# A change to a kernel

A Trainium2 kernel in raw Bass. Each change is traced through the code before it is run; then its result is given, and at the end why.

## The inputs

From the reference program:

~~~python
kernel_name = 'mk_cond_seq_d2_seqx_r4_13ce27'
~~~

The reference program's inputs, by name, type and shape:

~~~text
x: float32 [16, 256, 256]
cond_1024: float32 [16, 256]
mask_BxSxSx11_ik0: int32 [16, 256, 256, 11]
L0_cond_W_self: float32 [256, 512]
L0_cond_b_self: float32 [256]
L0_cond_w_bias: float32 [11]
L0_cond_b_bias: float32 []
L0_cond_Wq: float32 [2, 256, 256]
L0_cond_bq: float32 [2, 256]
L0_cond_Wk: float32 [2, 256, 256]
L0_cond_bk: float32 [2, 256]
L0_cond_Wout: float32 [2, 16, 16, 256]
L0_cond_bout: float32 [2, 256]
L1_cond_mat_qkv_w: float32 [768, 256]
L1_cond_q_bias: float32 [256]
L1_cond_v_bias: float32 [256]
L1_cond_scale_mul: float32 [1, 16, 1, 1]
L1_cond_proj_w: float32 [256, 256]
L1_cond_proj_b: float32 [256]
L1_cond_ada_w: float32 [1536, 256]
L1_cond_ada_b: float32 [1536]
L1_cond_fc1_w: float32 [1024, 256]
L1_cond_fc1_b: float32 [1024]
L1_cond_fc2_w: float32 [256, 1024]
L1_cond_fc2_b: float32 [256]
~~~

## The kernel

This version passes the check below. Parts that the changes do not touch are left out, as marked.

~~~python
from contextlib import ExitStack
import concourse.bass as bass
from concourse import mybir
from concourse.alu_op_type import AluOpType as ALU
F32 = mybir.dt.float32
BF16 = mybir.dt.bfloat16
F32R = mybir.dt.float32r
I32 = mybir.dt.int32
ACT = mybir.ActivationFunctionType
AX_X = mybir.AxisListType.X
P = 128
B, N, F = 16, 256, 256
T = N // P
C2 = F // P
H, HD = 16, 16
HT = P // HD
M, L = 20, 11
G4 = 4 * M
DFF = 1024
NEG = -9000000000000000.0
LN_EPS = 1e-06
NORM_EPS2 = 1e-24
MAX_SCALE_MUL = 4.605170185988092
SEED = 1597463007.0
SLOT = 16
NSLOT = 6
KROWS = NSLOT * SLOT
HH = T * 2 * H
E2 = T * 2 * M
Q_PARTS = (0, 0, 0, 1, 1, 2)
K_PARTS = (0, 1, 2, 0, 1, 0)
def ge(eng, sem, value):
    if not isinstance(value, int) or value > 0:
        eng.wait_ge(sem, value)
def turns(turn, eng, stages, first=0, last=B):
    def peeled(i):
        turn(*(i - back if 0 <= i - back < B else None for back in range(stages)), i % 2)
# ... lines 38 to 44 left out
def loads(b, par):
    return (b - par) * 8 + 16
def following(f):
    return None if f is None or (isinstance(f, int) and f == B - 1) else f + 1
def build(nc, t):
    with ExitStack() as top:
        def alloc(scope, name, shape, dt=F32):
            return scope.enter_context(nc.sbuf_tensor(name, shape, dt))
        def sems(scope, *names):
            return [scope.enter_context(nc.semaphore(n)) for n in names]
        ps = top.enter_context(nc.psum_tensor("ps", [P, 8, 512], F32))
        x_res = alloc(top, "x_res", [P, B * T, F])
        ident = alloc(top, "ident", [P, P])
        ident_b = alloc(top, "ident_b", [P, P], BF16)
        ones = alloc(top, "ones", [P, P])
# ... lines 60 to 72 left out
        b_v = alloc(top, "b_v", [P, C2])
        b_proj = alloc(top, "b_proj", [P, C2])
        b_fc1 = alloc(top, "b_fc1", [P, DFF // P])
        b_fc2 = alloc(top, "b_fc2", [P, C2])
        head_scale = alloc(top, "head_scale", [P, H])
        place_offset = alloc(top, "place_offset", [HT, 2])
        late_weights, = sems(top, "late_weights")
        LATE = 9 * 16
        early = top.enter_context(ExitStack())
        stats = alloc(early, "stats", [P, T, 6])
        mean_var = alloc(early, "mean_var", [P, T, 2])
        var_eps = alloc(early, "var_eps", [P, T])
        rstd = alloc(early, "rstd", [P, T])
# ... lines 86 to 99 left out
        ones_b = alloc(early, "ones_b", [P, H * N * 2 // P], BF16)
        ada_in, = sems(top, "ada_in")
        xT_in, adj_in = (sems(top, f"{n}_even", f"{n}_odd") for n in ("xT_in", "adj_in"))
        with ExitStack() as graph:
# ... lines 104 to 110 left out
            b_label = alloc(graph, "b_label", [P, 1])
            q_cond = alloc(graph, "q_cond", [P, C2, B])
            k_all = alloc(graph, "k_all", [P, 2 * C2, B * M])
            v_all = alloc(graph, "v_all", [P, 2 * C2, B * M])
            b_ada = alloc(graph, "b_ada", [P, 6 * C2])
            silu = alloc(graph, "silu", [P, C2, B])
            xT = alloc(graph, "xT", [P, 2, C2, N])
            adj = alloc(graph, "adj", [P, 2, T * 2 * M * L], I32)
            with ExitStack() as setup:
                w_c = alloc(setup, "w_c", [P, C2, F])
                w_k = alloc(setup, "w_k", [P, 2, C2, F])
                w_o = alloc(setup, "w_o", [P, 2, C2, F])
                b_k = alloc(setup, "b_k", [P, 2, C2])
# ... lines 124 to 140 left out
                def _(sp):
                    sp.dma_start(condT[:], t["condT"].rearrange("(k p) b -> p k b", p=P)).then_inc(first_in, 16)
                    sp.dma_start(w_c[:], t["w_selfT"][F:2 * F, :].rearrange("(k p) n -> p k n", p=P)).then_inc(first_in, 16)
                    sp.dma_start(w_x[:], t["w_selfT"][0:F, :].rearrange("(k p) n -> p k n", p=P)).then_inc(first_in, 16)
                    for k in range(C2):
                        sp.dma_start(x20[:, k, :].rearrange("p (b m) -> p b m", m=M),
                                     t["xT"][k * P:(k + 1) * P, :].rearrange("p (b n) -> p b n", b=B)[:, :, 0:M]
                                     ).then_inc(first_in, 16)
                    sp.dma_start(w_k[:], t["w_kT"].rearrange("d (k p) n -> p d k n", p=P)).then_inc(kv_in, 16)
                    sp.dma_start(w_o[:], t["w_oT"].rearrange("d (k p) n -> p d k n", p=P)).then_inc(kv_in, 16)
                    sp.dma_start(w_q[:], t["w_qT"].rearrange("d (k p) n -> p d k n", p=P)).then_inc(kv_in, 16)
                    sp.dma_start(w_ada[:], t["w_adaT"].rearrange("(k p) n -> p k n", p=P)).then_inc(ada_in, 16)
                    sp.dma_start(xT[:, 0], t["xT"][:, 0:N].rearrange("(k p) n -> p k n", p=P)).then_inc(xT_in[0], 16)
                    sp.dma_start(adj[:, 0].rearrange("p (t e) -> p t e", t=T),
                                 t["adj"][0:N, :].rearrange("(t p) e -> p t e", p=P)).then_inc(adj_in[0], 16)
                    for dst, src in ((w_qkv, t["w_qkvT"]), (w_proj, t["w_projT"]), (w_fc1, t["w_fc1T"]),
                                     (w_fc2, t["w_fc2T"])):
                        sp.dma_start(dst[:], src.rearrange("(k p) n -> p k n", p=P)).then_inc(late_weights, 16)
                    for dst, src in ((b_v, t["b_v"]), (b_proj, t["b_proj"]), (b_fc1, t["b_fc1"]), (b_fc2, t["b_fc2"])):
                        sp.dma_start(dst[:], src).then_inc(late_weights, 16)
                    sp.wait_ge(kv_in, 48)
                    sp.wait_ge(small_in, 13 * 16)
                @block.gpsimd
                def _(pool):
                    nc.gpsimd.memset(ident[:], 0.0).then_inc(chain, 1)
                    nc.gpsimd.memset(head_of_row[:], 1.0).then_inc(chain, 1)
                    nc.gpsimd.memset(ones[:], 1.0).then_inc(consts_set, 1)
                    nc.gpsimd.memset(neg_half[:], -0.5).then_inc(consts_set, 1)
                    nc.gpsimd.memset(ln_eps[:], LN_EPS).then_inc(consts_set, 1)
                    nc.gpsimd.memset(zero[:], 0.0).then_inc(consts_set, 1)
                    nc.gpsimd.memset(ones_b[:], 1.0).then_inc(chain, 1)
                    nc.gpsimd.memset(three_halves[:], 1.5).then_inc(chain, 1)
                    pool.wait_ge(chain, 4)
                    nc.gpsimd.affine_select(out=ident[:], in_=ident[:], compare_op=ALU.not_equal, fill=1.0, base=0,
                                            pattern=[[-1, P]], channel_multiplier=1).then_inc(consts_set, 1)
                    nc.gpsimd.affine_select(out=head_of_row[:], in_=head_of_row[:], compare_op=ALU.is_ge, fill=0.0,
                                            base=0, pattern=[[-HD, HT]], channel_multiplier=1).then_inc(chain, 1)
                    pool.wait_ge(chain, 5)
                    nc.gpsimd.affine_select(out=head_of_row[:], in_=head_of_row[:], compare_op=ALU.is_ge, fill=0.0,
                                            base=HD - 1, pattern=[[HD, HT]], channel_multiplier=-1).then_inc(consts_set, 1)
                    pool.wait_ge(consts_set, 6)
                    nc.gpsimd.tensor_copy(ident_b[:], ident[:]).then_inc(consts_set, 1)
                    nc.gpsimd.tensor_scalar(row_head[:], head_of_row[:], 1.0 / 3.0, 0.0, ALU.mult, ALU.add).then_inc(consts_set, 1)
                @block.scalar
                def _(act):
                    for dst, src in ((b_self, t["b_self"]), (b_ada, t["b_ada"])):
                        act.dma_start(dst[:], src).then_inc(small_in, 16)
                    for dst, src in ((b_k, t["b_k"]), (b_q, t["b_q"]), (b_out, t["b_out"])):
                        act.dma_start(dst[:], src).then_inc(small_in, 16)
                    act.dma_start(w_label[:], t["w_label"].partition_broadcast(P)).then_inc(small_in, 16)
                    act.dma_start(b_label[:], t["b_label"].partition_broadcast(P)).then_inc(small_in, 16)
                    act.dma_start(scale_in[:], t["scale_mul"].partition_broadcast(P)).then_inc(small_in, 16)
                    act.dma_start(bias_qk[:, 0:F], t["b_qkv_q"].partition_broadcast(P)).then_inc(small_in, 16)
                    for e in range(2):
                        for i in range(2):
                            act.dma_start(place_offset[e::2, i:i + 1], t["scale_mul"][8 * e + 4 * i:8 * e + 4 * i + 4].unsqueeze(1)
                                          ).then_inc(small_in, 16)
                    act.wait_ge(first_in, 80)
                    nc.scalar.activation(exp_neg[:], condT[:], ACT.Exp, scale=-1.0).then_inc(exp_made, 1)
                    act.wait_ge(small_in, 13 * 16)
                    act.wait_ge(clamped, 1)
                    nc.scalar.activation(head_scale[:], scale_in[:], ACT.Exp).then_inc(exp_made, 1)
                    act.wait_ge(place_clamped, 1)
                    nc.scalar.activation(place_offset[:], place_offset[:], ACT.Exp).then_inc(place_exp, 1)
                    for c in range(2 * C2):
                        act.wait_ge(kv_mm, 2 * c + 1)
                        nc.scalar.activation(k_all[:, c, :], ps[:, 4, 0:B * M], ACT.Identity,
                                             bias=b_k[:, c // C2, c % C2:c % C2 + 1]).then_inc(kv_out, 1)
                        act.wait_ge(kv_mm, 2 * c + 2)
                        nc.scalar.activation(v_all[:, c, :], ps[:, 5, 0:B * M], ACT.Copy).then_inc(kv_out, 1)
                @block.vector
                def _(dve):
                    nc.vector.memset(bias_qk[:, F:2 * F], 0.0).then_inc(late_weights, 16)
                    dve.wait_ge(small_in, 13 * 16)
                    nc.vector.tensor_scalar(scale_in[:], scale_in[:], MAX_SCALE_MUL, None, ALU.min).then_inc(clamped, 1)
                    nc.vector.tensor_scalar(b_q[:], b_q[:], float(HD) ** -0.5, None, ALU.mult).then_inc(clamped, 1)
                    nc.vector.tensor_tensor(b_out_sum[:], b_out[:, 0, :], b_out[:, 1, :], ALU.add).then_inc(clamped, 1)
                    nc.vector.tensor_scalar(place_offset[:], place_offset[:], MAX_SCALE_MUL, None, ALU.min).then_inc(place_clamped, 1)
                    dve.wait_ge(exp_made, 1)
                    nc.vector.tensor_scalar(sig[:], exp_neg[:], 1.0, None, ALU.add).then_inc(sig_made, 1)
                    dve.wait_ge(sig_made, 1)
                    nc.vector.reciprocal(sig[:], sig[:]).then_inc(sig_made, 1)
                    dve.wait_ge(sig_made, 2)
                    nc.vector.tensor_tensor(silu[:], condT[:], sig[:], ALU.mult).then_inc(silu_made, 1)
                    dve.wait_ge(cond_mm, 1)
                    nc.vector.tensor_copy(q_cond[:], ps[:, 0, 0:C2 * B].rearrange("p (k b) -> p k b", b=B)).then_inc(cond_out, 1)
                    dve.wait_ge(sum20_mm, 1)
                    nc.vector.tensor_scalar(nz20[:], ps[:, 1, 0:B * M], 0.0, None, ALU.not_equal).then_inc(nz_made, 1)
                    dve.wait_ge(nz_made, 1)
                    dve.wait_ge(cond_out, 1)
                    for k in range(C2):
                        nc.vector.tensor_tensor(cond20[:, k, :].rearrange("p (b m) -> p b m", m=M),
                                                nz20[:].rearrange("p (b m) -> p b m", m=M),
                                                q_cond[:, k, :].unsqueeze(2).broadcast_to([P, B, M]), ALU.mult).then_inc(cond20_made, 1)
                    dve.wait_ge(cond20_made, C2)
                    dve.wait_ge(feat20_mm, 1)
                    for k in range(C2):
                        nc.vector.scalar_tensor_tensor(out=feat20[:, k, :], in0=ps[:, 2 + k, 0:B * M], scalar=b_self[:, k:k + 1],
                                                       in1=cond20[:, k, :], op0=ALU.add, op1=ALU.add).then_inc(feat20_made, 1)
                    dve.wait_ge(place_exp, 1)
                    nc.vector.tensor_scalar(place_offset[:], place_offset[:], -2.0 / 3.0, None, ALU.mult).then_inc(place_exp, 1)
                @block.tensor
                def _(pe):
                    pe.wait_ge(first_in, 80)
                    for f in range(C2):
                        for k in range(C2):
                            mm = nc.tensor.matmul(ps[:, 0, f * B:(f + 1) * B], w_c[:, k, f * P:(f + 1) * P], condT[:, k, :],
                                                  start=(k == 0), stop=(k == C2 - 1))
                    mm.then_inc(cond_mm, 1)
                    pe.wait_ge(consts_set, 7)
                    for k in range(C2):
                        mm = nc.tensor.matmul(ps[:, 1, 0:B * M], ones[:], x20[:, k, :], start=(k == 0), stop=(k == C2 - 1))
                    mm.then_inc(sum20_mm, 1)
                    for f in range(C2):
                        for k in range(C2):
                            mm = nc.tensor.matmul(ps[:, 2 + f, 0:B * M], w_x[:, k, f * P:(f + 1) * P], x20[:, k, :],
                                                  start=(k == 0), stop=(k == C2 - 1))
                    mm.then_inc(feat20_mm, 1)
                    pe.wait_ge(kv_in, 48)
                    pe.wait_ge(feat20_made, C2)
                    for c in range(2 * C2):
                        d, f = c // C2, c % C2
                        for bank, w in ((4, w_k), (5, w_o)):
                            ge(pe, kv_out, 2 * c + bank - 5)
                            for k in range(C2):
                                mm = nc.tensor.matmul(ps[:, bank, 0:B * M], w[:, d, k, f * P:(f + 1) * P], feat20[:, k, :],
                                                      start=(k == 0), stop=(k == C2 - 1))
                            mm.then_inc(kv_mm, 1)
            graph_buffers = allocate_graph(alloc, graph)
            g = dict(
                x_res=x_res, ident=ident, ones=ones, head_of_row=head_of_row, w_x=w_x, w_q=w_q, b_self=b_self, b_q=b_q,
                b_out_sum=b_out_sum, w_label=w_label, b_label=b_label, q_cond=q_cond, k_all=k_all, v_all=v_all, xT=xT, adj=adj, ada=ada,
                w_ada=w_ada, b_ada=b_ada, silu=silu, ada_in=ada_in, xT_in=xT_in, adj_in=adj_in, ident_b=ident_b, ones_b=ones_b,
                neg_half=neg_half, ln_eps=ln_eps, w_qkv=w_qkv, w_proj=w_proj, bias_qk=bias_qk, b_v=b_v, b_proj=b_proj,
                head_scale=head_scale, late_weights=late_weights, LATE=LATE, place_offset=place_offset, stats=stats,
                mean_var=mean_var, var_eps=var_eps, rstd=rstd, x_hat=x_hat, x1T=x1T, qk=qk, squares=squares, sum_sq=sum_sq,
                minus_half=minus_half, root=root, root_sq=root_sq, root_err=root_err, three_halves=three_halves,
# ... lines 278 to 280 left out
        stages(nc, top, early, attention, t, alloc, sems, ps, g, graph_buffers)
def halves(ps, bank):
    return ps[:, bank, :].rearrange("p (a n) -> p a n", a=2)
def allocate_graph(alloc, scope):
    x_in = alloc(scope, "x_in", [P, 2, T, F])
    weighted = alloc(scope, "weighted", [P, E2 * L])
    count = alloc(scope, "count", [P, E2])
    no_edge = alloc(scope, "no_edge", [P, E2])
    label_bias = alloc(scope, "label_bias", [P, E2])
    edge_bias = alloc(scope, "edge_bias", [P, 2, T, 2, M])
    nz = alloc(scope, "nz", [P, N])
    cond = alloc(scope, "cond", [P, C2, N])
    qT = alloc(scope, "qT", [P, 2, 2, C2, N])
    k_blocks = alloc(scope, "k_blocks", [P, 2, 2 * C2, HT, M])
    v_masked = alloc(scope, "v_masked", [P, 2 * C2, HT, M])
    v_blocks = alloc(scope, "v_blocks", [G4, 2, H // 2, 64])
    scores = alloc(scope, "scores", [P, 2, 2, T, H, M])
    row_max = alloc(scope, "row_max", [P, 2, T, H])
    total = alloc(scope, "row_sum", [P, 2, T, H])
    inverse = alloc(scope, "row_inverse", [P, 2, T, H])
    weightT = alloc(scope, "weightT", [G4, 2, T, 4, P])
    mixT = alloc(scope, "mixT", [P, C2, N])
    return (x_in, weighted, count, no_edge, label_bias, edge_bias, nz, cond, qT, k_blocks, v_masked, v_blocks, scores, row_max, total, inverse, weightT, mixT)
def norm_stats(nc, x_res, b, stats, stats_made):
    for tt in range(T):
        nc.vector.bn_stats(stats[:, tt, :], x_res[:, bass.ds(b * T + tt, 1), :].rearrange("p a f -> p (a f)")).then_inc(stats_made, 1)
def norm_moments(nc, stats, mean_var, mv_made):
    for tt in range(T):
        nc.vector.bn_aggr(mean_var[:, tt, :], stats[:, tt, :]).then_inc(mv_made, 1)
def norm_root(pool, nc, b, mean_var, g, var_eps, rstd, mv_made, eps_made, rstd_made):
    pool.wait_ge(mv_made, T * (b + 1))
    nc.gpsimd.tensor_tensor(var_eps[:], mean_var[:, :, 1], g["ln_eps"][:, 0:T], ALU.add).then_inc(eps_made, 1)
    pool.wait_ge(eps_made, b + 1)
    nc.gpsimd.tensor_tensor(rstd[:], var_eps[:], g["neg_half"][:, 0:T], ALU.pow).then_inc(rstd_made, 1)
def stages(nc, scope, early, attention, t, alloc, sems, ps, g, graph_buffers):
    x_res, ident, ones, head_of_row = g["x_res"], g["ident"], g["ones"], g["head_of_row"]
    w_x, w_q, b_self, b_q, b_out_sum = g["w_x"], g["w_q"], g["b_self"], g["b_q"], g["b_out_sum"]
    w_label, b_label, q_cond, k_all, v_all = g["w_label"], g["b_label"], g["q_cond"], g["k_all"], g["v_all"]
    xT, adj, xT_in, adj_in = g["xT"], g["adj"], g["xT_in"], g["adj_in"]
    ada, w_ada, b_ada, silu, ada_in = g["ada"], g["w_ada"], g["b_ada"], g["silu"], g["ada_in"]
    (x_in, weighted, count, no_edge, label_bias, edge_bias, nz, cond, qT, k_blocks, v_masked, v_blocks, scores, row_max, total, inverse, weightT, mixT) = graph_buffers
    ident_b, ones_b = g["ident_b"], g["ones_b"]
    w_qkv, w_proj, bias_qk = g["w_qkv"], g["w_proj"], g["bias_qk"]
    b_v, b_proj, head_scale = g["b_v"], g["b_proj"], g["head_scale"]
    place_offset, row_head, rest, parts = g["place_offset"], g["row_head"], g["rest"], g["parts"]
    stats, mean_var, var_eps, rstd, x_hat, x1T = g["stats"], g["mean_var"], g["var_eps"], g["rstd"], g["x_hat"], g["x1T"]
    qk, squares, sum_sq, minus_half, root = g["qk"], g["squares"], g["sum_sq"], g["minus_half"], g["root"]
    root_sq, root_err, three_halves = g["root_sq"], g["root_err"], g["three_halves"]
    qkn = squares
    x_arrived = sems(scope, "x_in_arrived_even", "x_in_arrived_odd")
    (sums_mm, nz_made, cond_made, feat_mm, feat_out, q_mm, q_out, kb_made, vm_made, vt_mm,
     vb_made, cnt_made, lab_w, lab_made, neg_made, edge_made, aff_mm, aff_out, edge_max, shifted, weight_exp,
     sum_made, rec_made, norm_made, wT_mm, wT_out, mix_mm, mixT_made, out_mm, x_made, ada_mm, ada_out) = sems(
        scope, "sums_mm", "nz_made_g", "cond_made", "feat_mm", "feat_out", "q_mm", "q_out",
        "kb_made", "vm_made", "vt_mm", "vb_made", "cnt_made", "lab_w", "lab_made", "neg_made", "edge_made",
        "aff_mm", "aff_out", "edge_max", "shifted", "weight_exp", "sum_made", "rec_made", "norm_made", "wT_mm", "wT_out",
        "mix_mm", "mixT_made", "out_mm", "x_made", "ada_mm", "ada_out")
    KP = (N + 2) // 3
    parts_dram = nc.dram_tensor("parts_dram", (2, HT, 3, HD, C2 * N), BF16, kind="Internal").ap()
    key_sums = alloc(attention, "key_sums", [P, C2 * KP])
# ... lines 341 to 358 left out
    DT = DFF // P
    PAIRS = B // 2
    TT = 2 * T
    W = 2 * N
    STEPS = PAIRS * DT
    LAG, FC1_BANKS, RAW, H_SLOTS = 2, 3, 3, 4
    LEAD = 2
    FC1, FC2_BANK, XT_BANK, OUT_BANK = (1, 4, 0), 2, 6, 5
    CHUNKS = 4
    FIRST_AT = (4, 6)
    OUT_AT = (2, 4)
    NORM_AT = 3
# ... lines 371 to 406 left out
    def half(x, h):
        return x[:, h * N:(h + 1) * N]
    def xt_bank(n, k):
        return XT_BANK + k if n else FC1[k]
    ADA_AT = (0, 1)
    MOMENTS_AT = (4, B - 1)
    def feat_at(b):
        return x_res[:, bass.ds(b * T, T), :]
    SLOTS = 10
    ROOT = 13
    ROOTS_ON_VECTOR = 2
    GROUPS = 8
    GROUPS_AT = ((), (0,), (1,), (2,), (3,), (4,), (5,), (6,), (7,), ())
    VALUES = (3, 4, 6, 9)
    QK_BANK, PV_BANK, SIDE, COLS = 2, 0, 5, 6
    ROW_BANKS = (4, 1)
    MAX_BANK = ROW_BANKS[1]
    def groups(b, s):
        return () if b is None else GROUPS_AT[s]
    def group_of(n):
        return n // 4, n // 2 % 2, n % 2
    @block.sync
    def _(sp):
        def graph_turn(f, b, c, par):
            if f is not None and not (isinstance(f, int) and f == 0):
                ge(sp, feat_mm, f - 1)
                sp.dma_start(xT[:, par], t["xT"][:, bass.ds(f * N, N)].rearrange("(k p) n -> p k n", p=P)).then_inc(xT_in[par], 16)
                ge(sp, lab_w, f - 1)
                ge(sp, cnt_made, f - 1)
                sp.dma_start(adj[:, par].rearrange("p (t e) -> p t e", t=T),
                             t["adj"][bass.ds(f * N, N), :].rearrange("(t p) e -> p t e", p=P)).then_inc(adj_in[par], 16)
            if b is not None:
                ge(sp, x_made, b - 1)
                sp.dma_start(x_in[:, 1 - par], t["x"][bass.ds(b * N, N), :].rearrange("(t p) f -> p t f", p=P)
                             ).then_inc(x_arrived[1 - par], 16)
        turns(graph_turn, sp, 3)
        def max_row(b, par, i):
            sp.wait_ge(m_out, 2 * b + i + 1)
            sp.dma_start(q_stack[KROWS:KROWS + 1, par, HT * i:HT * (i + 1)], neg_maxT[:, i, :]).then_inc(m_row_in[i], 16)
        def put_part(n, par, part, made):
            for w in range(2):
                sp.wait_ge(made, 2 * n + w + 1)
                sp.dma_start(parts_dram[w, :, part], parts[:, par, w, part]).then_inc(low_out if part == 2 else parts_out, 16)
        def rows(stack, par, at, n):
            return stack[at * SLOT:(at + n) * SLOT, par].rearrange("p (h c) n -> p h (c n)", c=C2)
        def whole(w, part, n):
            return parts_dram[w, :, part:part + n].rearrange("h a d x -> (a d) h x")
# ... lines 454 to 460 left out
        def get_low(n, par):
            sp.wait_ge(low_out, 2 * 16 * (n + 1))
            sp.dma_start(rows(q_stack, par, NSLOT - 1, 1), whole(0, 2, 1)).then_inc(stack_in, 16)
            sp.dma_start(rows(k_stack, par, 2, 1), whole(1, 2, 1)).then_inc(stack_in, 16)
# ... lines 465 to 483 left out
        turns(turn, sp, 4, first=1, last=B + 2)
# ... lines 485 to 488 left out
        for par in range(2):
# ... lines 490 to 493 left out
        def shift(b, par, d):
            pool.wait_ge(edge_max, 2 * b + d + 1)
            nc.gpsimd.tensor_tensor(scores[:, par, d], scores[:, par, d], row_max[:, d].unsqueeze(3).broadcast_to([P, T, H, M]),
                                    ALU.subtract).then_inc(shifted, 1)
        def normalise(b, par, d):
            pool.wait_ge(rec_made, 2 * b + d + 1)
            nc.gpsimd.tensor_tensor(scores[:, par, d], scores[:, par, d], inverse[:, d].unsqueeze(3).broadcast_to([P, T, H, M]),
                                    ALU.mult).then_inc(norm_made, 1)
        def graph_turn(f, b, c, par):
            if b is not None:
                shift(b, 1 - par, 0)
            if f is not None:
                ge(pool, aff_mm, 2 * (f - 1))
                for k in range(2 * C2):
                    nc.gpsimd.tensor_tensor(k_blocks[:, par, k], k_all[:, k, bass.ds(f * M, M)].unsqueeze(1).broadcast_to([P, HT, M]),
                                            own, ALU.mult).then_inc(kb_made, 1)
            if b is not None:
                shift(b, 1 - par, 1)
            if f is not None:
                ge(pool, vt_mm, 2 * f)
                for k in range(2 * C2):
                    nc.gpsimd.tensor_tensor(v_masked[:, k], v_all[:, k, bass.ds(f * M, M)].unsqueeze(1).broadcast_to([P, HT, M]),
                                            own, ALU.mult).then_inc(vm_made, 1)
            if isinstance(f, int) and f in MOMENTS_AT:
                norm_root(pool, nc, MOMENTS_AT.index(f), mean_var, g, var_eps, rstd, mv_made, eps_made, rstd_made)
            if b is not None:
                normalise(b, 1 - par, 0)
                normalise(b, 1 - par, 1)
        turns(graph_turn, pool, 3)
        def link(f, n, ins):
            ins.then_inc(root_step, 1)
            pool.wait_ge(root_step, f * ROOT + n)
# ... lines 526 to 539 left out
        def low_part(f, par, w):
            pool.wait_ge(mid_made, 2 * f + w + 1)
            nc.gpsimd.tensor_tensor(parts[:, par, w, 2, :], rest[:, w, :], parts[:, par, w, 1, :], ALU.subtract).then_inc(low_made, 1)
# ... lines 543 to 576 left out
        def ffn_root(n):
            pool.wait_ge(mv_made_f, TT * (n + 1))
            nc.gpsimd.tensor_tensor(var_eps_f[:], mean_var_f[:, :, 1], g["ln_eps"][:], ALU.add).then_inc(eps_made_f, 1)
            pool.wait_ge(eps_made_f, n + 1)
            nc.gpsimd.tensor_tensor(rstd_f[:], var_eps_f[:], g["neg_half"][:], ALU.pow).then_inc(rstd_made_f, 1)
# ... lines 582 to 609 left out
    def _(act):
        def exponentials(b, par, d):
            act.wait_ge(shifted, 2 * b + d + 1)
            nc.scalar.activation(scores[:, par, d], scores[:, par, d], ACT.Exp).then_inc(weight_exp, 1)
        def take_queries(f, par, d):
            act.wait_ge(q_mm, 2 * f + d + 1)
            for k in range(C2):
                nc.scalar.activation(qT[:, par, d, k, :], halves(ps, 2 + d)[:, k, :], ACT.Identity,
                                     bias=b_q[:, d, k:k + 1], scale=float(HD) ** -0.5).then_inc(q_out, 1)
        def take_weights(c, d):
            act.wait_ge(wT_mm, 2 * c + d + 1)
            ge(act, mix_mm, c)
            nc.scalar.activation(weightT[:, d], ps[0:G4, 6:8, :].rearrange("p t (c n) -> p t c n", c=4),
                                 ACT.Copy).then_inc(wT_out, 1)
        def take_values(b, par):
            act.wait_ge(vt_mm, 2 * b + 2)
            ge(act, mix_mm, b - 1)
            nc.scalar.activation(v_blocks[:, par], ps[0:G4, 0, :].rearrange("p (c v) -> p c v", v=64),
                                 ACT.Copy).then_inc(vb_made, 1)
        def graph_turn(f, b, c, par):
            if f is not None:
                act.wait_ge(nz_made, f + 1)
                ge(act, feat_out, f)
                for k in range(C2):
                    nc.scalar.activation(cond[:, k, :], nz[:], ACT.Identity, bias=b_self[:, k:k + 1],
                                         scale=q_cond[:, k, bass.ds(f, 1)]).then_inc(cond_made, 1)
            if c is not None:
                take_weights(c, 0)
                take_weights(c, 1)
            if f is not None:
                take_queries(f, par, 0)
            if b is not None:
                exponentials(b, 1 - par, 0)
                take_values(b, 1 - par)
                exponentials(b, 1 - par, 1)
            if f is not None:
                ge(act, aff_mm, 2 * (f - 1))
                take_queries(f, par, 1)
        turns(graph_turn, act, 3)
        def shift_scale(n, par, bank=SIDE):
            act.wait_ge(xt_mm, n + 1)
            ge(act, v_mm, n - 1)
            for k in range(C2):
                nc.scalar.activation(x1T[:, par, k, :], halves(ps, bank)[:, k, :], ACT.Identity,
                                     bias=ada[:, 4 * C2 + k, bass.ds(n, 1)],
                                     scale=ada[:, 2 * C2 + k, bass.ds(n, 1)]).then_inc(x1_out, 1)
        def square(f, tt):
            act.wait_ge(qk_out, T * f + tt + 1)
            ge(act, qkt_mm, 2 * f)
            nc.scalar.activation(squares[:, tt, :], qk[:, tt, :], ACT.Square).then_inc(sq_made, 1)
# ... lines 660 to 666 left out
        def take_maxima(b, i):
            act.wait_ge(m_mm, 2 * b + i + 1)
            ge(act, m_row_in[i], 16 * b)
            nc.scalar.activation(neg_maxT[:, i, :], ps[0:HT, MAX_BANK, 0:N // 2].bitcast(BF16), ACT.Identity,
                                 bias=place_offset[:, i:i + 1]).then_inc(m_out, 1)
        def probabilities(c, s):
            act.wait_ge(st_mm, 8 * c + s + 1)
            ge(act, pv_mm, 4 * c + s // 2 - 1)
            nc.scalar.activation(probsT[:, s % 4, :], ps[:, COLS:COLS + 2, :].rearrange("p a n -> p (a n)"),
                                 ACT.Exp).then_inc(exp_made, 1)
        def take_sums(c, i):
            act.wait_ge(pv_mm, 4 * c + 2 * i + 2)
            ge(act, otok_mm, c)
            nc.scalar.activation(o_sumsT[:, i, :], ps[:, PV_BANK, :], ACT.Copy).then_inc(os_out, 1)
        def add_bias_v(d):
            act.wait_ge(ot_mm, d + 1)
            ge(act, proj_mm, d)
            for k in range(C2):
                nc.scalar.activation(oT[:, k, :], halves(ps, SIDE)[:, k, :], ACT.Identity, bias=b_v[:, k:k + 1]).then_inc(ot_out, 1)
# ... lines 686 to 699 left out
        def mid(f, par):
            for w in range(2):
                act.wait_ge(rest_made, 2 * f + w + 1)
                nc.scalar.activation(parts[:, par, w, 1, :], rest[:, w, :], ACT.Copy).then_inc(mid_made, 1)
# ... lines 704 to 784 left out
    def _(dve):
        def moments(n):
            dve.wait_ge(x_made, n + 1)
            norm_stats(nc, x_res, n, stats, stats_made)
            dve.wait_ge(stats_made, T * (n + 1))
            norm_moments(nc, stats, mean_var, mv_made)
        def normalise(n):
            dve.wait_ge(rstd_made, n + 1)
            ge(dve, xt_mm, n)
            for tt in range(T):
                nc.vector.tensor_scalar(x_hat[:, tt, :], x_res[:, bass.ds(n * T + tt, 1), :].rearrange("p a f -> p (a f)"),
                                        mean_var[:, tt, 0:1], rstd[:, tt:tt + 1], ALU.subtract, ALU.mult).then_inc(xhat_made, 1)
        def graph_scores(b, par, d):
            dve.wait_ge(edge_made, b + 1)
            dve.wait_ge(aff_mm, 2 * b + d + 1)
            ge(dve, wT_mm, 2 * (b - 2) + d + 1)
            for tt in range(T):
                nc.vector.tensor_tensor(
                    scores[:, par, d, tt], ps[:, 4 + tt, 0:H * M].rearrange("p (h m) -> p h m", m=M),
                    edge_bias[:, par, tt, d, :].unsqueeze(1).broadcast_to([P, H, M]), ALU.add).then_inc(aff_out, 1)
            dve.wait_ge(aff_out, T * (2 * b + d + 1))
            nc.vector.tensor_reduce(row_max[:, d], scores[:, par, d], AX_X, ALU.max).then_inc(edge_max, 1)
        def nonzero(f):
            dve.wait_ge(sums_mm, f + 1)
            ge(dve, cond_made, C2 * f)
            nc.vector.tensor_scalar(nz[:], halves(ps, 4)[:, 0, :], 0.0, None, ALU.not_equal).then_inc(nz_made, 1)
        def features(f):
            dve.wait_ge(feat_mm, f + 1)
            dve.wait_ge(cond_made, C2 * (f + 1))
            nc.vector.tensor_tensor(feat_at(f), halves(ps, 1), cond[:], ALU.add).then_inc(feat_out, 1)
        def label_products(f, par):
            dve.wait_ge(adj_in[par], loads(f, par))
            edges = adj[:, par].rearrange("p (e l) -> p e l", l=L)
            nc.vector.tensor_reduce(count[:], edges, AX_X, ALU.add).then_inc(cnt_made, 1)
            nc.vector.tensor_tensor(weighted[:].rearrange("p (e l) -> p e l", l=L), edges,
                                    w_label[:].unsqueeze(1).broadcast_to([P, E2, L]), ALU.mult).then_inc(lab_w, 1)
        def label_sums(f, par):
            dve.wait_ge(cnt_made, f + 1)
            nc.vector.tensor_scalar(no_edge[:], count[:], 0.0, NEG, ALU.is_le, ALU.mult).then_inc(neg_made, 1)
            dve.wait_ge(lab_w, f + 1)
            nc.vector.tensor_reduce(label_bias[:], weighted[:].rearrange("p (e l) -> p e l", l=L), AX_X,
                                    ALU.add).then_inc(lab_made, 1)
        def edge_biases(f, par):
            dve.wait_ge(neg_made, f + 1)
            dve.wait_ge(lab_made, f + 1)
            nc.vector.scalar_tensor_tensor(out=edge_bias[:, par].rearrange("p t d m -> p (t d m)"), in0=label_bias[:],
                                           scalar=b_label[:, 0:1], in1=no_edge[:], op0=ALU.add, op1=ALU.add).then_inc(edge_made, 1)
        def sums(b, par, d):
            dve.wait_ge(weight_exp, 2 * b + d + 1)
            nc.vector.tensor_reduce(total[:, d], scores[:, par, d], AX_X, ALU.add).then_inc(sum_made, 1)
            dve.wait_ge(sum_made, 2 * b + d + 1)
            nc.vector.reciprocal(inverse[:, d], total[:, d]).then_inc(rec_made, 1)
# ... lines 837 to 842 left out
        def graph_residual(c, par):
            dve.wait_ge(out_mm, c + 1)
            dve.wait_ge(x_arrived[par], loads(c, par))
            dve.wait_ge(mixT_made, C2 * (c + 1))
            nc.vector.scalar_tensor_tensor(
                out=x_res[:, bass.ds(c * T, T), :].rearrange("p t f -> p (t f)"), in0=ps[:, 0, :], scalar=0.0,
                in1=x_in[:, par].rearrange("p t f -> p (t f)"), op0=ALU.max, op1=ALU.add).then_inc(x_made, 1)
        def take_ada(i):
            dve.wait_ge(ada_mm, i + 1)
            for j in range(3 * C2 * i, 3 * C2 * (i + 1)):
                scaled = 2 * C2 <= j < 4 * C2
                nc.vector.tensor_scalar(ada[:, j, :], ps[:, 6 + i, j * B:(j + 1) * B], b_ada[:, j:j + 1],
                                        1.0 if scaled else 0.0, ALU.add, ALU.add).then_inc(ada_out, 1)
        def graph_turn(f, b, c, par):
            if f is not None:
                nonzero(f)
                features(f)
            if b is not None:
                graph_scores(b, 1 - par, 0)
            if f is not None:
                label_products(f, par)
            if b is not None:
                graph_scores(b, 1 - par, 1)
            if isinstance(f, int) and f in MOMENTS_AT:
                moments(MOMENTS_AT.index(f))
            if c is not None:
                take_output(c)
            if b is not None:
                sums(b, 1 - par, 0)
            if f is not None:
                label_sums(f, par)
            if b is not None:
                sums(b, 1 - par, 1)
            if f is not None:
                edge_biases(f, par)
            if c is not None:
                graph_residual(c, par)
            if isinstance(f, int) and f == MOMENTS_AT[0]:
                normalise(0)
            if isinstance(f, int) and f in ADA_AT:
                take_ada(ADA_AT.index(f))
        turns(graph_turn, dve, 3)
        def take_qk(f, tt):
            dve.wait_ge(qk_mm, T * f + tt + 1)
            ge(dve, sq_made, T * f)
            nc.vector.tensor_tensor(qk[:, tt, :], ps[:, QK_BANK + tt, :], bias_qk[:], ALU.add).then_inc(qk_out, 1)
        def sum_squares(f, tt):
            dve.wait_ge(sq_made, T * f + tt + 1)
            nc.vector.tensor_reduce(sum_sq[:, tt * 2 * H:(tt + 1) * 2 * H], squares[:, tt].rearrange("p (h d) -> p h d", d=HD), AX_X,
                                    ALU.add).then_inc(ss_made, 1)
        def first_guess(f):
# ... lines 894 to 896 left out
            dve.wait_ge(seeded, 4 * f + 1)
            nc.vector.tensor_scalar(minus_half[:], sum_sq[:], -0.5, None, ALU.mult).then_inc(seeded, 1)
            ge(dve, qkn_made, f)
            nc.vector.tensor_scalar(root[0][:].bitcast(I32), sum_sq[:].bitcast(I32), 1, None, ALU.arith_shift_right).then_inc(seeded, 1)
# ... lines 901 to 949 left out
        def residual(d):
            dve.wait_ge(res_mm, d + 1)
            x = x_res[:, bass.ds(d * T, T), :].rearrange("p t f -> p (t f)")
            nc.vector.tensor_tensor(x, ps[:, SIDE, :], x, ALU.add).then_inc(res_made, 1)
# ... lines 954 to 995 left out
        def statistics(n):
            for tt in range(TT):
                nc.vector.bn_stats(stats_f[:, tt, :], x_res[:, n * TT + tt, :]).then_inc(stats_made_f, 1)
        def ffn_moments(n):
            dve.wait_ge(stats_made_f, TT * (n + 1))
            for tt in range(TT):
                nc.vector.bn_aggr(mean_var_f[:, tt, :], stats_f[:, tt, :]).then_inc(mv_made_f, 1)
# ... lines 1003 to 1074 left out
    def _(pe):
        def raw_scores(b, par, d):
            pe.wait_ge(q_out, 4 * b + 2 * d + 2)
            pe.wait_ge(kb_made, 2 * C2 * (b + 1))
            ge(pe, aff_out, T * (2 * b + d))
            if d == 0:
                pe.wait_ge(nz_made, B if following(b) is None else b + 2)
                pe.wait_ge(vm_made, 2 * C2 * (b + 1))
                if not isinstance(b, int) or b < B - 1:
                    ge(pe, x_made, b - 1)
            elif not isinstance(b, int) or b < B - 1:
                pe.wait_ge(vt_mm, 2 * b + 1)
            for tt in range(T):
                for k in range(C2):
                    mm = nc.tensor.matmul(ps[:, 4 + tt, k * HT * M:(k + 1) * HT * M], qT[:, par, d, k, tt * P:(tt + 1) * P],
                                          k_blocks[:, par, C2 * d + k].rearrange("p h m -> p (h m)"), start=True, stop=True)
            mm.then_inc(aff_mm, 1)
        def row_sums(f, par):
            pe.wait_ge(xT_in[par], loads(f, par))
            ge(pe, aff_out, 2 * T * (f - 1))
            for k in range(C2):
                mm = nc.tensor.matmul(halves(ps, 4)[:, 0, :], ones[:], xT[:, par, k, :], start=(k == 0), stop=(k == C2 - 1))
            mm.then_inc(sums_mm, 1)
        def features(f, par):
            ge(pe, mixT_made, C2 * (f - 2))
            for m in range(C2):
                for k in range(C2):
                    mm = nc.tensor.matmul(halves(ps, 1)[:, m, :], w_x[:, k, m * P:(m + 1) * P], xT[:, par, k, :],
                                          start=(k == 0), stop=(k == C2 - 1))
            mm.then_inc(feat_mm, 1)
        def queries(f, d):
            pe.wait_ge(feat_out, f + 1)
            ge(pe, q_out, 2 * C2 * f)
            for m in range(C2):
                for k in range(C2):
                    mm = nc.tensor.matmul(halves(ps, 2 + d)[:, m, :], w_q[:, d, k, m * P:(m + 1) * P], feat_at(f)[:, k, :],
                                          start=(k == 0), stop=(k == C2 - 1))
            mm.then_inc(q_mm, 1)
        def values_transposed(b, j):
            for k in range(2 * C2):
# ... lines 1115 to 1119 left out
        def modulations(i):
            if i == 0:
                pe.wait_ge(ada_in, 16)
            for j in range(3 * C2 * i, 3 * C2 * (i + 1)):
                for k in range(C2):
                    mm = nc.tensor.matmul(ps[:, 6 + i, j * B:(j + 1) * B], w_ada[:, k, j * P:(j + 1) * P], silu[:, k, :],
                                          start=(k == 0), stop=(k == C2 - 1))
            mm.then_inc(ada_mm, 1)
# ... lines 1128 to 1137 left out
        def graph_channels(c, par, fronts):
            pe.wait_ge(wT_out, 2 * c + 2)
            pe.wait_ge(feat_out, fronts)
            pe.wait_ge(vb_made, c + 1)
            for m in range(C2):
# ... lines 1143 to 1151 left out
                for k in range(C2):
                    mm = nc.tensor.transpose(ps[:, 0, (C2 * tt + k) * P:(C2 * tt + k + 1) * P], mixT[:, k, tt * P:(tt + 1) * P],
                                             ident[:])
            mm.then_inc(out_mm, 1)
        def graph_turn(f, b, c, par):
            if f is not None:
                row_sums(f, par)
                features(f, par)
            if isinstance(f, int) and f in ADA_AT:
                modulations(ADA_AT.index(f))
            if c is not None:
                weights_of(c, par, 0)
            if b is not None:
                raw_scores(b, 1 - par, 0)
                values_transposed(b, 0)
            if c is not None:
                weights_of(c, par, 1)
            if f is not None:
                queries(f, 0)
            if b is not None:
                raw_scores(b, 1 - par, 1)
                values_transposed(b, 1)
            if c is not None:
                graph_channels(c, par, B if f is None else f + 1)
            if f is not None:
                queries(f, 1)
            if c is not None:
                graph_tokens(c, B if b is None else b + 1)
# ... lines 1180 to 1332 left out
        PASSES = ((0, 0), (0, 1), (1, 0))
# ... lines 1334 to 1429 left out
def kernel(x, cond_1024, mask_BxSxSx11_ik0, L0_cond_W_self, L0_cond_b_self, L0_cond_w_bias, L0_cond_b_bias, L0_cond_Wq,
# ... lines 1431 to 1436 left out
    def columns(a):
        a = np.asarray(a)
        return np.moveaxis(a.reshape(*a.shape[:-1], a.shape[-1] // P, P), -1, 0)
# ... lines 1440 to 1456 left out
    for name, a in arrays.items():
        a = np.ascontiguousarray(a)
        sent[f"in_{name}"] = a
        tensors[name] = nc.dram_tensor(f"in_{name}", a.shape, mybir.dt.from_np(a.dtype), kind="ExternalInput").ap()
    tensors["out"] = nc.dram_tensor("out_x", (B * N, F), F32, kind="ExternalOutput").ap()
# ... lines 1462 to 1465 left out
~~~

## The check

Each version is built for the chip and then run in the instruction-level simulator with its race detector on. The run must end, and the outputs must be finite and agree with the reference within bounds. A version can fail by a data race, a semaphore race, a deadlock, NaN or inf, wrong values, a read of memory that it has not written, or a refusal by the build. The simulator fills memory that was never written with NaN and refuses most reads of bytes that still belong to an earlier tile.

## Change 1, to the kernel above

~~~diff
--- before.py
+++ after.py
@@ -76,7 +76,7 @@
         b_fc2 = alloc(top, "b_fc2", [P, C2])
         head_scale = alloc(top, "head_scale", [P, H])
         place_offset = alloc(top, "place_offset", [HT, 2])
-        late_weights, = sems(top, "late_weights")
+        ones_sq_set, late_weights = sems(top, "ones_sq_set", "late_weights")
         LATE = 9 * 16
         early = top.enter_context(ExitStack())
         stats = alloc(early, "stats", [P, T, 6])
@@ -114,6 +114,7 @@
             v_all = alloc(graph, "v_all", [P, 2 * C2, B * M])
             b_ada = alloc(graph, "b_ada", [P, 6 * C2])
             silu = alloc(graph, "silu", [P, C2, B])
+            ones_sq = alloc(graph, "ones_sq", [P, P], BF16)
             xT = alloc(graph, "xT", [P, 2, C2, N])
             adj = alloc(graph, "adj", [P, 2, T * 2 * M * L], I32)
             with ExitStack() as setup:
@@ -166,6 +167,7 @@
                     nc.gpsimd.memset(head_of_row[:], 1.0).then_inc(chain, 1)
                     nc.gpsimd.memset(ones[:], 1.0).then_inc(consts_set, 1)
                     nc.gpsimd.memset(neg_half[:], -0.5).then_inc(consts_set, 1)
+                    nc.gpsimd.memset(ones_sq[:], 1.0).then_inc(ones_sq_set, 1)
                     nc.gpsimd.memset(ln_eps[:], LN_EPS).then_inc(consts_set, 1)
                     nc.gpsimd.memset(zero[:], 0.0).then_inc(consts_set, 1)
                     nc.gpsimd.memset(ones_b[:], 1.0).then_inc(chain, 1)
@@ -268,6 +270,7 @@
                             mm.then_inc(kv_mm, 1)
             graph_buffers = allocate_graph(alloc, graph)
             g = dict(
+                ones_sq=ones_sq, ones_sq_set=ones_sq_set,
                 x_res=x_res, ident=ident, ones=ones, head_of_row=head_of_row, w_x=w_x, w_q=w_q, b_self=b_self, b_q=b_q,
                 b_out_sum=b_out_sum, w_label=w_label, b_label=b_label, q_cond=q_cond, k_all=k_all, v_all=v_all, xT=xT, adj=adj, ada=ada,
                 w_ada=w_ada, b_ada=b_ada, silu=silu, ada_in=ada_in, xT_in=xT_in, adj_in=adj_in, ident_b=ident_b, ones_b=ones_b,
@@ -288,7 +291,9 @@
     no_edge = alloc(scope, "no_edge", [P, E2])
     label_bias = alloc(scope, "label_bias", [P, E2])
     edge_bias = alloc(scope, "edge_bias", [P, 2, T, 2, M])
-    nz = alloc(scope, "nz", [P, N])
+    row_total = alloc(scope, "row_total", [P, T])
+    summed = alloc(scope, "summed", [P, T, F], BF16)
+    nz_diag = alloc(scope, "nz_diag", [P, T, P], BF16)
     cond = alloc(scope, "cond", [P, C2, N])
     qT = alloc(scope, "qT", [P, 2, 2, C2, N])
     k_blocks = alloc(scope, "k_blocks", [P, 2, 2 * C2, HT, M])
@@ -300,7 +305,7 @@
     inverse = alloc(scope, "row_inverse", [P, 2, T, H])
     weightT = alloc(scope, "weightT", [G4, 2, T, 4, P])
     mixT = alloc(scope, "mixT", [P, C2, N])
-    return (x_in, weighted, count, no_edge, label_bias, edge_bias, nz, cond, qT, k_blocks, v_masked, v_blocks, scores, row_max, total, inverse, weightT, mixT)
+    return (x_in, weighted, count, no_edge, label_bias, edge_bias, row_total, summed, nz_diag, cond, qT, k_blocks, v_masked, v_blocks, scores, row_max, total, inverse, weightT, mixT)
 def norm_stats(nc, x_res, b, stats, stats_made):
     for tt in range(T):
         nc.vector.bn_stats(stats[:, tt, :], x_res[:, bass.ds(b * T + tt, 1), :].rearrange("p a f -> p (a f)")).then_inc(stats_made, 1)
@@ -318,8 +323,8 @@
     w_label, b_label, q_cond, k_all, v_all = g["w_label"], g["b_label"], g["q_cond"], g["k_all"], g["v_all"]
     xT, adj, xT_in, adj_in = g["xT"], g["adj"], g["xT_in"], g["adj_in"]
     ada, w_ada, b_ada, silu, ada_in = g["ada"], g["w_ada"], g["b_ada"], g["silu"], g["ada_in"]
-    (x_in, weighted, count, no_edge, label_bias, edge_bias, nz, cond, qT, k_blocks, v_masked, v_blocks, scores, row_max, total, inverse, weightT, mixT) = graph_buffers
-    ident_b, ones_b = g["ident_b"], g["ones_b"]
+    (x_in, weighted, count, no_edge, label_bias, edge_bias, row_total, summed, nz_diag, cond, qT, k_blocks, v_masked, v_blocks, scores, row_max, total, inverse, weightT, mixT) = graph_buffers
+    ident_b, ones_b, ones_sq = g["ident_b"], g["ones_b"], g["ones_sq"]
     w_qkv, w_proj, bias_qk = g["w_qkv"], g["w_proj"], g["bias_qk"]
     b_v, b_proj, head_scale = g["b_v"], g["b_proj"], g["head_scale"]
     place_offset, row_head, rest, parts = g["place_offset"], g["row_head"], g["rest"], g["parts"]
@@ -328,10 +333,11 @@
     root_sq, root_err, three_halves = g["root_sq"], g["root_err"], g["three_halves"]
     qkn = squares
     x_arrived = sems(scope, "x_in_arrived_even", "x_in_arrived_odd")
-    (sums_mm, nz_made, cond_made, feat_mm, feat_out, q_mm, q_out, kb_made, vm_made, vt_mm,
+    x_tokens_in = sems(scope, "x_tokens_even", "x_tokens_odd")
+    (totals_made, diag_made, nz_mm, cond_made, feat_mm, feat_out, q_mm, q_out, kb_made, vm_made, vt_mm,
      vb_made, cnt_made, lab_w, lab_made, neg_made, edge_made, aff_mm, aff_out, edge_max, shifted, weight_exp,
      sum_made, rec_made, norm_made, wT_mm, wT_out, mix_mm, mixT_made, out_mm, x_made, ada_mm, ada_out) = sems(
-        scope, "sums_mm", "nz_made_g", "cond_made", "feat_mm", "feat_out", "q_mm", "q_out",
+        scope, "totals_made", "diag_made", "nz_mm", "cond_made", "feat_mm", "feat_out", "q_mm", "q_out",
         "kb_made", "vm_made", "vt_mm", "vb_made", "cnt_made", "lab_w", "lab_made", "neg_made", "edge_made",
         "aff_mm", "aff_out", "edge_max", "shifted", "weight_exp", "sum_made", "rec_made", "norm_made", "wT_mm", "wT_out",
         "mix_mm", "mixT_made", "out_mm", "x_made", "ada_mm", "ada_out")
@@ -427,14 +433,20 @@
         return n // 4, n // 2 % 2, n % 2
     @block.sync
     def _(sp):
+        def x_tokens(f, par):
+            sp.dma_start(x_res[:, bass.ds(f * T, T), :], t["x"][bass.ds(f * N, N), :].rearrange("(t p) f -> p t f", p=P)
+                         ).then_inc(x_tokens_in[par], 16)
         def graph_turn(f, b, c, par):
             if f is not None and not (isinstance(f, int) and f == 0):
                 ge(sp, feat_mm, f - 1)
                 sp.dma_start(xT[:, par], t["xT"][:, bass.ds(f * N, N)].rearrange("(k p) n -> p k n", p=P)).then_inc(xT_in[par], 16)
                 ge(sp, lab_w, f - 1)
                 ge(sp, cnt_made, f - 1)
+                ge(sp, diag_made, f - 1)
                 sp.dma_start(adj[:, par].rearrange("p (t e) -> p t e", t=T),
                              t["adj"][bass.ds(f * N, N), :].rearrange("(t p) e -> p t e", p=P)).then_inc(adj_in[par], 16)
+            if f is not None:
+                x_tokens(f, par)
             if b is not None:
                 ge(sp, x_made, b - 1)
                 sp.dma_start(x_in[:, 1 - par], t["x"][bass.ds(b * N, N), :].rearrange("(t p) f -> p t f", p=P)
@@ -626,16 +638,26 @@
             ge(act, mix_mm, b - 1)
             nc.scalar.activation(v_blocks[:, par], ps[0:G4, 0, :].rearrange("p (c v) -> p c v", v=64),
                                  ACT.Copy).then_inc(vb_made, 1)
+        def row_totals(n, par):
+            act.wait_ge(x_tokens_in[par], loads(n, par))
+            ge(act, diag_made, n)
+            for tt in range(T):
+                nc.scalar.activation(summed[:, tt, :], x_res[:, bass.ds(n * T + tt, 1), :].rearrange("p a f -> p (a f)"), ACT.Copy,
+                                     accum_out=row_total[:, tt:tt + 1]).then_inc(totals_made, 1)
         def graph_turn(f, b, c, par):
-            if f is not None:
-                act.wait_ge(nz_made, f + 1)
+            if isinstance(f, int) and f == 0:
+                row_totals(0, 0)
+            if f is not None:
+                act.wait_ge(nz_mm, f + 1)
                 ge(act, feat_out, f)
                 for k in range(C2):
-                    nc.scalar.activation(cond[:, k, :], nz[:], ACT.Identity, bias=b_self[:, k:k + 1],
+                    nc.scalar.activation(cond[:, k, :], halves(ps, 4)[:, 0, :], ACT.Identity, bias=b_self[:, k:k + 1],
                                          scale=q_cond[:, k, bass.ds(f, 1)]).then_inc(cond_made, 1)
             if c is not None:
                 take_weights(c, 0)
                 take_weights(c, 1)
+            if following(f) is not None:
+                row_totals(following(f), 1 - par)
             if f is not None:
                 take_queries(f, par, 0)
             if b is not None:
@@ -805,9 +827,11 @@
             dve.wait_ge(aff_out, T * (2 * b + d + 1))
             nc.vector.tensor_reduce(row_max[:, d], scores[:, par, d], AX_X, ALU.max).then_inc(edge_max, 1)
         def nonzero(f):
-            dve.wait_ge(sums_mm, f + 1)
-            ge(dve, cond_made, C2 * f)
-            nc.vector.tensor_scalar(nz[:], halves(ps, 4)[:, 0, :], 0.0, None, ALU.not_equal).then_inc(nz_made, 1)
+            dve.wait_ge(totals_made, T * (f + 1))
+            ge(dve, nz_mm, f)
+            nc.vector.scalar_tensor_tensor(out=nz_diag[:], in0=row_total[:].unsqueeze(2).broadcast_to([P, T, P]), scalar=0.0,
+                                           in1=ident_b[:].unsqueeze(1).broadcast_to([P, T, P]), op0=ALU.not_equal, op1=ALU.mult
+                                           ).then_inc(diag_made, 1)
         def features(f):
             dve.wait_ge(feat_mm, f + 1)
             dve.wait_ge(cond_made, C2 * (f + 1))
@@ -854,8 +878,9 @@
                 nc.vector.tensor_scalar(ada[:, j, :], ps[:, 6 + i, j * B:(j + 1) * B], b_ada[:, j:j + 1],
                                         1.0 if scaled else 0.0, ALU.add, ALU.add).then_inc(ada_out, 1)
         def graph_turn(f, b, c, par):
-            if f is not None:
-                nonzero(f)
+            if isinstance(f, int) and f == 0:
+                nonzero(0)
+            if f is not None:
                 features(f)
             if b is not None:
                 graph_scores(b, 1 - par, 0)
@@ -875,6 +900,8 @@
                 sums(b, 1 - par, 1)
             if f is not None:
                 edge_biases(f, par)
+            if following(f) is not None:
+                nonzero(following(f))
             if c is not None:
                 graph_residual(c, par)
             if isinstance(f, int) and f == MOMENTS_AT[0]:
@@ -1078,7 +1105,7 @@
             pe.wait_ge(kb_made, 2 * C2 * (b + 1))
             ge(pe, aff_out, T * (2 * b + d))
             if d == 0:
-                pe.wait_ge(nz_made, B if following(b) is None else b + 2)
+                pe.wait_ge(cond_made, C2 * (B if following(b) is None else b + 2))
                 pe.wait_ge(vm_made, 2 * C2 * (b + 1))
                 if not isinstance(b, int) or b < B - 1:
                     ge(pe, x_made, b - 1)
@@ -1089,13 +1116,16 @@
                     mm = nc.tensor.matmul(ps[:, 4 + tt, k * HT * M:(k + 1) * HT * M], qT[:, par, d, k, tt * P:(tt + 1) * P],
                                           k_blocks[:, par, C2 * d + k].rearrange("p h m -> p (h m)"), start=True, stop=True)
             mm.then_inc(aff_mm, 1)
-        def row_sums(f, par):
+        def nonzero_rows(f):
+            pe.wait_ge(diag_made, f + 1)
+            ge(pe, aff_out, 2 * T * (f - 1))
+            if isinstance(f, int) and f == 0:
+                pe.wait_ge(g["ones_sq_set"], 1)
+            for tt in range(T):
+                mm = nc.tensor.matmul(halves(ps, 4)[:, 0, tt * P:(tt + 1) * P], ones_sq[:], nz_diag[:, tt, :], start=True, stop=True)
+            mm.then_inc(nz_mm, 1)
+        def features(f, par):
             pe.wait_ge(xT_in[par], loads(f, par))
-            ge(pe, aff_out, 2 * T * (f - 1))
-            for k in range(C2):
-                mm = nc.tensor.matmul(halves(ps, 4)[:, 0, :], ones[:], xT[:, par, k, :], start=(k == 0), stop=(k == C2 - 1))
-            mm.then_inc(sums_mm, 1)
-        def features(f, par):
             ge(pe, mixT_made, C2 * (f - 2))
             for m in range(C2):
                 for k in range(C2):
@@ -1155,7 +1185,7 @@
             mm.then_inc(out_mm, 1)
         def graph_turn(f, b, c, par):
             if f is not None:
-                row_sums(f, par)
+                nonzero_rows(f)
                 features(f, par)
             if isinstance(f, int) and f in ADA_AT:
                 modulations(ADA_AT.index(f))
~~~

### Trace

1. Hunks in order.
- Semaphore `ones_sq_set` at top scope.
- `ones_sq` [P,P] BF16 in graph scope, filled by GpSimd in setup; both go into `g`.
- `nz` is replaced by `row_total` [P,T] F32, `summed` [P,T,F] BF16 and `nz_diag` [P,T,P] BF16.
- `sums_mm` and `nz_made` are replaced by `totals_made`, `diag_made`, `nz_mm` and the pair `x_tokens_in`.
- Sync: new DMA into `x_res` rows of f, and a wait on `diag_made`.
- Scalar: `row_totals`; `cond` now reads PSUM bank 4.
- Vector: `nonzero` builds `nz_diag`, moved to the end of the previous turn.
- Tensor: `raw_scores` waits on `cond_made`; `nonzero_rows` writes bank 4; `features` takes over the `xT_in` wait.

2. Does the extra setup memset disturb a count? `consts_set` still gets ones, neg_half, ln_eps and zero (4), then two selects (6). `chain` is untouched. The new memset increments only `ones_sq_set`, to 1, and PE waits for 1 at f=0. `ones_sq` sits in `graph`, outside `setup`, so it stays allocated when `setup` closes.

3. Space per partition: `nz` frees 1024 bytes; 8 + 1024 + 512 + 256 = 1800 are added. Growth is about 776 bytes, and the full total cannot be formed from the printed lines.

4. Who writes `ident_b` before Vector's first `nonzero(0)`? GpSimd's copy in the setup block. Vector has no wait on `consts_set`. The next block begins after the setup block closes; the printed code crosses the same boundary with `k_all` (Scalar writes, GpSimd reads in turn 0 behind no `kv_out` wait) and with setup memory reused by `x_in`. The boundary must therefore join the engines with their work complete. The new read lies behind the same join.

5. `x_tokens_in` values. DMA 0 takes even to 16, DMA 1 takes odd to 16, DMA 2 takes even to 32. `loads(0,0)`=16, `loads(1,1)`=16, `loads(2,0)`=32, `loads(15,1)`=128, which is eight odd loads. In turn f=1, `row_totals(following(f), 1 - par)` is n=2 with parity 0, value 32: correct. Can DMAs 0 and 2 be in flight together? Sync at f=2 waits `diag_made` 1; diag 0 follows `totals_made` 2, which follows Scalar's wait for 16. At f=7 it waits for 6, so diag 5 is done and load 5 has been consumed. No wait can be filled by the wrong load.

6. `x_res` rows of f are now written by DMA, read by Scalar, then overwritten by Vector `features(f)`. Vector waits `cond_made` 2(f+1); Scalar issued those after `nz_mm` f+1; PE issued that after `diag_made` f+1; Vector issued that after `totals_made` 2(f+1), whose increments are attached to the reading activations. Each link is a completion, so both WAR and WAW are ordered. `moments(0)` and the residuals touch other batches or come later.

7. Reuse of `row_total` and `summed`: `ge(act, diag_made, n)` for n=1 waits for 1, so diag 0 has read `row_total`. At n=8 the value 8 means diags 0 to 7 are done. `nz_diag`: `ge(dve, nz_mm, n)` means matmul n-1 has finished before the overwrite.

8. Bank 4. Does `nonzero_rows(f)` meet the Scalar read of `cond` f-1? At f=1 no `raw_scores` has run yet, but PE needs `diag_made` 2, issued by Vector at the end of turn 0 after `features(0)` waited `cond_made` 2. In a middle turn, f=8, `diag_made` 9 comes after `cond_made` 16. Vector's score reads: `aff_out` 2·2·7=28 covers b=0..6, and b=7 is only written later. `raw_scores(7,0)` waits `cond_made` 2·9=18, so Scalar's bank 4 reads for f=8 are complete. Last, b=15: `following` gives None, so the wait is 32, all that exist. No two engines share bank 4.

9. Is the product right? `nz_diag[p,tt,j]` is (row_total[p,tt] != 0)·ident[p,j]. Ones transposed times that gives nz of token tt·128+j on every partition, columns tt·128 on. The x load uses `(t p)`, the same order. Each product is one matmul with start=True. The Trainium skill's PSUM page says a starting matmul clears bits over the bank but not data, so the first half survives the second start. 0 and 1 are exact in bf16. A zero token sums to zero both ways, barring cancellation.

10. Operands: Scalar may read fp32 PSUM. `Copy` with `accum_out` goes to an F32 [P,1] slice; the skill's activation page sums fp32 results, so the bf16 `summed` does not round the total. The Vector instruction has two SBUF inputs, both at partition 0, and a bf16 SBUF output. The matmul is bf16 on both sides.

11. Deadlock, turn f. Vector's late `nonzero(f+1)` needs Scalar `row_totals(f+1)`, behind `take_weights(c,1)`. PE reaches `weights_of(c,1)` after `raw_scores(b,0)`, which needs `cond_made` from the head of Scalar's turn and `x_made` b-1 from Vector's turn f-1. Scalar's own `diag_made` f+1 was issued by Vector in turn f-1. Sync's turn f+1 load needs `feat_mm`, `lab_w`, `cnt_made` and `diag_made` at f, all from turn f-1 or before, and its turn f `x_in` needs `x_made` f-2, also from turn f-1. In turn 0 Scalar runs totals 0, Vector diag 0, PE matmul 0: no cycle. Parts of `take_output`, `graph_channels` and `graph_tokens` are left out.

12. Can `following(f)` reach 16 with a register f, and so wait for load 16 or pass the end of `x_res`? `turns` is left out in part. But `isinstance(f, int) and f in MOMENTS_AT`, with B-1 in it, makes sense only if turn 15 has an integer f; there `following` returns None and both calls are skipped. The printed lines point away from this fault.

13. Removed waits. Row sums' `xT_in` wait moved to `features`, the only remaining `xT` reader, and the refill still waits `feat_mm`. Vector's `cond_made` guard on `nz` goes with `nz`; `cond` itself keeps `ge(act, feat_out, f)`. Six semaphores are added and two dropped.

14. Weighing: no fault is found. The riskiest new access is the DMA into `x_res` under the later `features` write, closed by `dve.wait_ge(cond_made, C2 * (f + 1))` through the chain of step 6. The remaining doubts are the hidden `turns` and the space total. The version is expected to pass.

Verdict before the run: it passes the check (chance of passing: 83 in 100).

### Result

The version passed the check.

## Why change 1 passed

A near version failed with a semaphore race:

~~~text
SemaphoreRace: Activation (I-1453) waits for semaphore $129 x_tokens_in >= 16, which can be met by SP (I-217) (incremented it to 16) and also by SP (I-221) (incremented it to 48): on hardware the wait may pass after either.
~~~

From that version to this one (the hunks that bear on the fault; 4 others are left out):

~~~diff
--- before.py
+++ after.py
@@ -334,8 +334,9 @@
     qkn = squares
     x_arrived = sems(scope, "x_in_arrived_even", "x_in_arrived_odd")
-    (x_tokens_in, totals_made, diag_made, nz_mm, cond_made, feat_mm, feat_out, q_mm, q_out, kb_made, vm_made, vt_mm,
+    x_tokens_in = sems(scope, "x_tokens_even", "x_tokens_odd")
+    (totals_made, diag_made, nz_mm, cond_made, feat_mm, feat_out, q_mm, q_out, kb_made, vm_made, vt_mm,
      vb_made, cnt_made, lab_w, lab_made, neg_made, edge_made, aff_mm, aff_out, edge_max, shifted, weight_exp,
      sum_made, rec_made, norm_made, wT_mm, wT_out, mix_mm, mixT_made, out_mm, x_made, ada_mm, ada_out) = sems(
-        scope, "x_tokens_in", "totals_made", "diag_made", "nz_mm", "cond_made", "feat_mm", "feat_out", "q_mm", "q_out",
+        scope, "totals_made", "diag_made", "nz_mm", "cond_made", "feat_mm", "feat_out", "q_mm", "q_out",
         "kb_made", "vm_made", "vt_mm", "vb_made", "cnt_made", "lab_w", "lab_made", "neg_made", "edge_made",
         "aff_mm", "aff_out", "edge_max", "shifted", "weight_exp", "sum_made", "rec_made", "norm_made", "wT_mm", "wT_out",
@@ -433,11 +434,8 @@
     @block.sync
     def _(sp):
-        def x_tokens(n):
-            sp.dma_start(x_res[:, bass.ds(n * T, T), :], t["x"][bass.ds(n * N, N), :].rearrange("(t p) f -> p t f", p=P)
-                         ).then_inc(x_tokens_in, 16)
+        def x_tokens(f, par):
+            sp.dma_start(x_res[:, bass.ds(f * T, T), :], t["x"][bass.ds(f * N, N), :].rearrange("(t p) f -> p t f", p=P)
+                         ).then_inc(x_tokens_in[par], 16)
         def graph_turn(f, b, c, par):
-            if isinstance(f, int) and f == 0:
-                x_tokens(0)
-                x_tokens(1)
             if f is not None and not (isinstance(f, int) and f == 0):
                 ge(sp, feat_mm, f - 1)
@@ -445,8 +443,9 @@
                 ge(sp, lab_w, f - 1)
                 ge(sp, cnt_made, f - 1)
+                ge(sp, diag_made, f - 1)
                 sp.dma_start(adj[:, par].rearrange("p (t e) -> p t e", t=T),
                              t["adj"][bass.ds(f * N, N), :].rearrange("(t p) e -> p t e", p=P)).then_inc(adj_in[par], 16)
-                if following(f) is not None:
-                    x_tokens(following(f))
+            if f is not None:
+                x_tokens(f, par)
             if b is not None:
                 ge(sp, x_made, b - 1)
@@ -640,13 +639,13 @@
             nc.scalar.activation(v_blocks[:, par], ps[0:G4, 0, :].rearrange("p (c v) -> p c v", v=64),
                                  ACT.Copy).then_inc(vb_made, 1)
-        def row_totals(n):
-            act.wait_ge(x_tokens_in, 16 * (n + 1))
+        def row_totals(n, par):
+            act.wait_ge(x_tokens_in[par], loads(n, par))
             ge(act, diag_made, n)
             for tt in range(T):
-                nc.scalar.activation(summed[:], x_res[:, bass.ds(n * T + tt, 1), :].rearrange("p a f -> p (a f)"), ACT.Copy,
+                nc.scalar.activation(summed[:, tt, :], x_res[:, bass.ds(n * T + tt, 1), :].rearrange("p a f -> p (a f)"), ACT.Copy,
                                      accum_out=row_total[:, tt:tt + 1]).then_inc(totals_made, 1)
         def graph_turn(f, b, c, par):
             if isinstance(f, int) and f == 0:
-                row_totals(0)
+                row_totals(0, 0)
             if f is not None:
                 act.wait_ge(nz_mm, f + 1)
~~~

The easiest place to break was the token load. A wait on a DMA count must not be fillable by a load that it does not count, unless that load's increment is ordered after the wait or after the increments that the wait counts. The Trainium skill's DMA page says each load's 16 increments come from engines that finish independently, and asks for one semaphore per in-flight slot.

In the near version turn 0 issued `x_tokens(0)` and `x_tokens(1)`, and turn 1 issued `x_tokens(2)`, all on `x_tokens_in`. In turn 1 `ge(sp, feat_mm, f - 1)`, `ge(sp, lab_w, f - 1)` and `ge(sp, cnt_made, f - 1)` have value 0 and wait for nothing, so three loads could be in flight. Scalar's first wait, `>= 16`, could then be met by the increment to 16 or by the one to 48. Those counts make I-217 load 0 and I-221 load 2, likely, since the message does not name the loads.

Here each parity has its own semaphore, and load f is issued in turn f. Load 2, the next on the even one, follows `ge(sp, diag_made, f - 1)` with value 1. Diag 0 follows `totals_made` 2, whose activations follow the wait for 16. The `lab_w` and `cnt_made` waits of value 1 give the same order through `features(0)` and `cond_made` 2, and the `feat_mm` wait gives it through the wait on `diag_made` in `nonzero_rows(0)`, so by the code the new `diag_made` wait is not the only guard.

On a chip. No chip run of this version is shown, and a pass in the simulator leaves that open.

The trace in hindsight. The forecast was right. Step 5 decided it: it asked whether loads 0 and 2 can be in flight together and followed `diag_made` back to the wait for 16. Recounted, `loads(2,0)` is 32, `loads(15,1)` is 128, and load 7's wait for 6 covers diag 5. Step 14 ranked the `x_res` overwrite as riskiest, while the near version broke on step 5's count; both were closed.

Step 4 inferred the join at the block's end from other crossings, and step 12 inferred an integer f in turn 15 because `turns` is left out in part. Step 11 also left unseen parts of the tensor and vector code open. The pass settles these, and step 3's unformed space total, for the build and simulator only.

To carry over. When a change adds a stream of DMA loads issued ahead of use, list which loads can be in flight at each wait, counting waits of value 0 in the first turns as none. Where a wait counts only the earlier of two loads sharing a semaphore, the later one's increment must be ordered after that wait or after the increments that it counts.
